# A change to a kernel

A Trainium2 kernel in raw Bass. Each change is traced through the code before it is run; then its result is given, and at the end why.

## The inputs

From the reference program:

~~~python
kernel_name = 'mk_seq_postln_d2_jaxref_r8_6058c7'
~~~

The reference program's inputs, by name, type and shape:

~~~text
L0_attn_resid: float32 [2, 2048, 128]
L0_attn_norm_w: float32 [128]
L0_attn_skip_w: float32 [256, 128]
L0_attn_in_w: float32 [256, 128]
L0_attn_conv_w: float32 [256, 1, 4]
L0_attn_conv_b: float32 [256]
L0_attn_Wd1: float32 [64, 256]
L0_attn_Wd2_w: float32 [256, 64]
L0_attn_Wd2_b: float32 [256]
L0_attn_WB: float32 [16, 256]
L0_attn_WC: float32 [16, 256]
L0_attn_A_log: float32 [256, 16]
L0_attn_W_D: float32 [256]
L0_attn_out_w: float32 [128, 256]
L0_ffn_weight: float32 [128, 128]
L0_ffn_bias: float32 [128]
L0_ffn_delta_w: float32 [128, 4]
L0_ffn_delta_act: float32 [1]
L1_attn_ln_gamma: float32 [128]
L1_attn_ln_beta: float32 [128]
L1_attn_Wq: float32 [128, 1024]
L1_attn_Wk: float32 [128, 1024]
L1_attn_Wv: float32 [128, 1024]
L1_attn_Wo: float32 [1024, 128]
L1_ffn_router_w: float32 [128, 8]
L1_ffn_router_b: float32 [8]
L1_ffn_sw1: float32 [128, 256]
L1_ffn_sb1: float32 [256]
L1_ffn_sw2: float32 [256, 128]
L1_ffn_sb2: float32 [128]
L1_ffn_rw1: float32 [8, 128, 256]
L1_ffn_rb1: float32 [8, 256]
L1_ffn_rw2: float32 [8, 256, 128]
L1_ffn_rb2: float32 [8, 128]
~~~

## The kernel

This version passes the check below. Parts that the changes do not touch are left out, as marked.

~~~python
from contextlib import ExitStack
import numpy as np
import concourse.bass as bass
from concourse import mybir
F32 = mybir.dt.float32
F32R = mybir.dt.float32r
BF16 = mybir.dt.bfloat16
U32 = mybir.dt.uint32
ALU = mybir.AluOpType
ACT = mybir.ActivationFunctionType
X_AXIS = mybir.AxisListType.X
P = 128
BANK = 512
BATCH, SEQ, D = 2, 2048, 128
TILES = SEQ // P
CHUNKS = SEQ // BANK
TPC = BANK // P
E, N, DDELTA, TAPS = 256, 16, 64, 4
EH = E // P
WINDOW = 512
# ... lines 21 to 25 left out
HEADS, DH = 16, 64
PAIRS = HEADS // 2
# ... lines 28 to 35 left out
    for _ in dims:
# ... lines 37 to 48 left out
    def sbuf(self, name, shape, dt=F32):
        return self.ctx.enter_context(self.nc.sbuf_tensor(name + self.tag, shape, dt))
# ... lines 51 to 68 left out
def layer_norm_dve(nc, dve, st, x, tiles, six, two, stat, var_ready, rstd_rough, factors, turn, done):
    shift, ss, y, t = (stat[:, i, 0:tiles] for i in range(4))
# ... lines 71 to 106 left out
    st.link(nc.vector.tensor_reduce(amax, x, X_AXIS, ALU.max, apply_absolute_value=True))
# ... lines 108 to 121 left out
def build(nc, ins, out):
    x_mid = [nc.dram_tensor(f"x_mid_{i}", (BATCH, SEQ, D), F32, kind="Internal").ap() for i in range(2)]
    with Phase(nc) as ph:
# ... lines 125 to 128 left out
        psum = ph.ctx.enter_context(nc.psum_tensor("psum", [P, 8 * BANK], F32))
# ... lines 130 to 146 left out
        with Phase(nc) as late:
            experts = expert_weights(late, ins, experts_loaded)
            tail = attention_tail(late)
            phase2(nc, ins, x_mid[0], x_mid[1], experts, tail, **shared)
            phase3(nc, ins, x_mid[0], x_mid[1], out, experts, tail, **shared)
def banks(psum, first, count=1, parts=P):
    return psum[0:parts, first * BANK:(first + count) * BANK]
def tokens(x, b, c):
    return x[bass.ds(b, 1), c * BANK:(c + 1) * BANK, :].rearrange("a (t p) d -> p (a t) d", p=P)
def phase1(nc, ins, x_out, ident, ident_bf, ones, exponent, psum):
    with Phase(nc) as ph:
# ... lines 158 to 185 left out
        with Phase(nc) as su, nc.Block() as block:
# ... lines 187 to 211 left out
            def _(act):
                for dst, src in loads[1::2]:
                    act.dma_start(dst, src).then_inc(weights, 16)
# ... lines 215 to 251 left out
            def _(pe):
                pe.wait_ge(w_quantised, 1)
                nc.tensor.transpose(psum[:, 0:D], qw[:, 0, :], ident[:]).then_inc(w_turned, 1)
# ... lines 255 to 269 left out
def mixer_inputs(nc, ph, ins, b, m):
# ... lines 271 to 277 left out
    with Phase(nc) as su, nc.Block() as block:
        delta_hid = su.sbuf("delta_hid", [P, SEQ])
        big = su.sbuf("big", [P, len(units), PIECE])
        loaded, step, var_ready, rstd_rough, normed, turned, xn_ready = (
            su.sem(s) for s in "loaded step var_ready rstd_rough normed turned xn_ready".split())
        conv_psum, conv_done, in_psum, tapped, tap_silu, skip_psum, skip_done = (
            su.sem(s) for s in "conv_psum conv_done in_psum tapped tap_silu skip_psum skip_done".split())
        bcd_psum, hid_done, d2_psum, abs_done, pos_done, soft, act_step, rows_done, rows_stored = (
            su.sem(s) for s in "bcd_psum hid_done d2_psum abs_done pos_done soft act_step rows_done rows_stored".split())
# ... lines 287 to 290 left out
        def _(sp):
            for c in range(CHUNKS):
                sp.dma_start(resid[:, c * TPC:(c + 1) * TPC, :], tokens(ins["resid"], b, c)).then_inc(loaded, 16)
# ... lines 294 to 300 left out
        def _(dve):
# ... lines 302 to 306 left out
            nc.vector.tensor_scalar(ss, ss, 1.0 / D, EPS, ALU.mult, ALU.add).then_inc(var_ready, 1)
# ... lines 308 to 421 left out
def mixer_scan(nc, m):
# ... lines 423 to 433 left out
    with Phase(nc) as su:
# ... lines 435 to 441 left out
        (cleared, c_turned, c_copied, a_ready, fed_ready, scanned, carried, turned, taken, summed, drained, turned_back,
         gated) = (su.sem(s) for s in (
            "cleared c_turned c_copied a_ready fed_ready scanned carried turned taken summed drained turned_back gated").split())
        b_loaded = [su.sem(f"b_loaded{k}") for k in range(ROWS)]
        carries = N * (WINDOWS - 1)
        with nc.Block() as block:
# ... lines 448 to 528 left out
            def _(pe):
# ... lines 530 to 532 left out
                def turn(i):
                    pe.wait_ge(scanned, EH * (i + 1))
                    for j in range(2):
# ... lines 536 to 540 left out
                        for k in range(2):
                            at = (2 * j + k) * P
# ... lines 543 to 545 left out
                def begin_sums(w):
# ... lines 547 to 551 left out
                    for j in range(2):
                        nc.tensor.matmul(sum_bank(j), zeros[:, 0:P], zeros[:], start=True, stop=False)
                        for k in range(2):
                            at = w * WINDOW + (2 * j + k) * P
# ... lines 556 to 585 left out
def mixer_output(nc, x_out, b, m):
    resid, work, dx, out_wT, stat, gain_act, ffn_parts, bias_parts, ones_bf, psum, ident_bf, six, two = (
        m[k] for k in "resid work dx out_wT stat gain_act ffn_parts bias_parts ones_bf psum ident_bf six two".split())
    with Phase(nc) as su:
# ... lines 590 to 594 left out
        projected, step, act_step, var_ready, rstd_rough, factors, normed, normed_act = (
            su.sem(s) for s in "projected step act_step var_ready rstd_rough factors normed normed_act".split())
        quantised, turned, turned_sb, multiplied, stored = (
            su.sem(s) for s in "quantised turned turned_sb multiplied stored".split())
        norm = (var_ready, rstd_rough, factors)
        HALF = TILES // 2
        with nc.Block() as block:
# ... lines 602 to 626 left out
            def _(dve):
                st = Steps(dve, step)
                flat = lambda ap: ap.rearrange("p t d -> p (t d)")
# ... lines 630 to 654 left out
            def _(sp):
                for c in range(CHUNKS):
                    sp.wait_ge(normed, HALF + (c + 1) * TPC // 2)
                    sp.wait_ge(normed_act, HALF + (c + 1) * TPC // 2)
                    sp.dma_start(tokens(x_out, b, c), resid[:, c * TPC:(c + 1) * TPC, :]).then_inc(stored, 16)
# ... lines 660 to 664 left out
                for turn in (1, 2):
                    layer_norm_act(nc, act, st, resid, TILES, stat, *norm, turn, normed_act)
        nc.all_engine_barrier(sems_to_clear=sem_range(su.sems))
# ... lines 668 to 675 stand in the diff
        stat = ph.sbuf("stat2", [P, 4, TILES])
        six = ph.sbuf("six2", [P, TILES, 6])
        two = ph.sbuf("two2", [P, TILES, 2])
# ... lines 679 to 684 left out
        q_main = ph.sbuf("q_main", [P, 2, SEQ], F32R)
# ... lines 686 to 689 left out
        shift = ph.sbuf("shift", [P, 2 * TPC, 64], BF16)
        common = {k: x for k, x in locals().items() if k not in ("nc", "x_in", "x_out", "ins", "ph", "experts", "tail")}
        common.update(tail)
        with Phase(nc) as su:
            zero_one = su.sbuf("zero_one", [P, 2])
            loaded, filled, cleared, step = (su.sem(s) for s in ("loaded", "filled", "cleared", "step"))
            with nc.Block() as block:
# ... lines 697 to 702 left out
                def _(pool):
                    nc.gpsimd.memset(experts["down_b"][:], 0.0).then_inc(cleared, 1)
                    nc.gpsimd.memset(shift[:], 0.0).then_inc(cleared, 1)
# ... lines 706 to 723 left out
def attention_input(nc, ins, x_in, b, m):
    xaT, attnT, stat, six, two, gamma, beta, psum, ident, w_qkv, w_o = (
        m[k] for k in "xaT attnT stat six two gamma beta psum ident w_qkv w_o".split())
    with Phase(nc, f"_{b}") as su:
        xa = su.sbuf("xa", [P, TILES, D])
        loaded, step, act_step, var_ready, rstd_rough, factors, normed, normed_act, turned, turned_sb, weights = (
            su.sem(s) for s in "loaded step act_step var_ready rstd_rough factors normed normed_act turned turned_sb weights".split())
        with nc.Block() as block:
            @block.sync
            def _(sp):
                for c in range(CHUNKS):
                    sp.dma_start(xa[:, c * TPC:(c + 1) * TPC, :], tokens(x_in, b, c)).then_inc(loaded, 16)
                for pair in range(2):
                    for i, w in enumerate(("Wq", "Wk", "Wv")):
                        sp.dma_start(w_qkv[:, pair, i, :], ins[w][:, pair * P:(pair + 1) * P]).then_inc(weights, 16)
                    sp.dma_start(w_o[:, pair, :], ins["Wo"][pair * P:(pair + 1) * P, :]).then_inc(weights, 16)
                sp.wait_ge(weights, 128)
            @block.vector
            def _(dve):
# ... lines 743 to 746 left out
                for c in range(CHUNKS):
                    dve.wait_ge(turned, c + 1)
                    nc.vector.tensor_scalar(xaT[:, b, c * BANK:(c + 1) * BANK], banks(psum, c), gamma[:, 0:1], beta[:, 0:1],
# ... lines 750 to 756 left out
            def _(pe):
                for c in range(CHUNKS):
                    pe.wait_ge(normed, (c + 1) * TPC // 2)
                    pe.wait_ge(normed_act, (c + 1) * TPC // 2)
                    for j in range(TPC):
                        last = nc.tensor.transpose(psum[:, c * BANK + j * P:c * BANK + (j + 1) * P], xa[:, c * TPC + j, :], ident[:])
# ... lines 763 to 782 stand in the diff
def hi(h):
    return slice(64 * h, 64 * h + 64)
def piece(c):
    return slice(c * BANK, (c + 1) * BANK)
def find_max(nc, to, q, k, c, n):
    j, quarter = n // CHUNKS, n % CHUNKS
    for h in range(2):
        last = nc.tensor.matmul(to[h], q[hi(h), c * BANK + j * P:c * BANK + (j + 1) * P],
                                k[hi(h), piece(quarter)], start=True, stop=True)
    return last
def read_max(nc, quarters, max_banks, n):
    return nc.vector.reduce_max(quarters[:, :, n], max_banks.rearrange("p (h k) -> p h k", h=2), X_AXIS)
def make_shift(nc, st, quarters, maxima, shift):
    each = quarters.rearrange("p h (j k) -> p (h j) k", k=CHUNKS)
    st.mark(nc.vector.tensor_reduce(maxima, each, X_AXIS, ALU.max, negate=True))
# ... lines 798 to 805 left out
def project(nc, dst, w, xaT, i):
# ... lines 807 to 811 left out
    for j in range(TPC):
        for h in range(2):
            at = (c * TPC + j) * P + 64 * h
# ... lines 815 to 819 left out
def attention_first(nc, b, m, experts):
    xaT, w_qkv, w_o, v, k_main, k_rest, q_main, q_rest, row_shift, quarters, shift, ident_bf, psum = (
        m[k] for k in "xaT w_qkv w_o v k_main k_rest q_main q_rest row_shift quarters shift ident_bf psum".split())
    with Phase(nc, f"_{b}") as su:
# ... lines 824 to 834 left out
        with nc.Block() as block:
            if experts is not None:
                @block.sync
                def _(sp):
                    for dst, src in experts["loads"]:
                        sp.dma_start(dst, src).then_inc(experts["loaded"], 16)
            @block.tensor
            def _(pe):
                def projection(i):
# ... lines 844 to 848 left out
                    project(nc, banks(psum, i % 4), w_qkv[:, 0], xaT[:, b], i).then_inc(proj_psum, 1)
                for i in range(CHUNKS + 1):
                    projection(i)
                for s, (c, n) in enumerate(steps):
                    pe.wait_ge(rounded, CHUNKS + 1 + c)
# ... lines 854 to 860 left out
                turn_shift(nc, banks(psum, 0), shift, ident_bf).then_inc(shift_psum, 1)
            @block.gpsimd
            def _(pool):
                for i in range(BY_V, 2 * CHUNKS):
                    pool.wait_ge(rounded, i + 1)
# ... lines 866 to 869 left out
            def _(act):
                for i in range(2 * CHUNKS):
                    main = km if i < CHUNKS else qm
                    act.wait_ge(proj_psum, i + 1)
                    nc.scalar.copy(main[:, piece(i % CHUNKS)], banks(psum, i % 4)).then_inc(rounded, 1)
# ... lines 875 to 881 left out
                for h in range(2):
                    at = 64 * h
                    nc.scalar.copy(row_shift[at:at + 2, 0, :], psum[at:at + 2, 0:BANK]).then_inc(shift_read, 1)
                act.wait_ge(rounded, 2 * CHUNKS)
# ... lines 886 to 888 left out
            def _(dve):
                st = Steps(dve, step)
                for i in range(BY_V):
                    dve.wait_ge(rounded, i + 1)
                    rest_part(nc.vector, banks(psum, i % 4), km, kr, i).then_inc(rest_done_v, 1)
                dve.wait_ge(rest_done_v, BY_V)
                for s, (c, n) in enumerate(steps):
                    dve.wait_ge(max_psum, s + 1)
                    read_max(nc, quarters[:, c % 2], max_banks(s), n).then_inc(max_read, 1)
                    if s == PAIR_MAXES - 1:
                        dve.wait_ge(max_read, PAIR_MAXES)
                        make_shift(nc, st, quarters[:, 0], maxima[:], shift).then_inc(shift_ready, 1)
                dve.wait_ge(max_read, len(steps))
        nc.all_engine_barrier(sems_to_clear=sem_range(su.sems))
def hand_out_banks(psum, turns, count, max_units, uses, at_turn):
    free = {n: 0.0 for n in SHARED_BANKS}
    holder, bank_of, in_front = {}, {}, {}
    now, vector, scalar = 0.0, 0.0, 0.0
    far = float("inf")
    def take(item):
# ... lines 909 to 911 left out
        now = max(now, free[n])
# ... lines 913 to 937 left out
    def use(i, place):
        nonlocal now
        if (i, place) in at_turn:
            k = at_turn[i, place]
            n = take(("use", k))
            now += SUPPOSED["use"]
            free[n] = now + SUPPOSED["hold"].get(uses[k][0], OTHER_HOLD)
    for u in range(LEAD_S):
        for _ in score_steps(u):
            pass
    for i in turns:
        first = i * TURN
        steps = (step for u in range(first + LEAD_S, min(first + LEAD_S + TURN, count)) for step in score_steps(u))
        for n in range(MAX_AT[-1] + 1):
# ... lines 952 to 966 stand in the diff
    GC, NEXT = ALL_PAIRS * CHUNKS, PAIRS * CHUNKS
    batch_of = lambda g: g // NEXT
    jobs = [("input", c, NEXT - 10 + c) for c in range(CHUNKS)] + [("output", c, NEXT - 1 + c) for c in range(CHUNKS)]
    job_at = {start: j for j, (_, _, start) in enumerate(jobs)}
    units = [(g, kt) for g in range(GC) for kt in range(KT)]
    turns = range(GC * TURNS)
# ... lines 973 to 1001 stand in the diff
        two_t = su.sbuf("two_t", [P, len(jobs), TPC, 2])
        factors = su.sbuf("factors", [P, len(jobs), 4, TPC])
        x_loaded, residual_loaded, stats_step, stats_done, var_ready, rough, refined, pool_step, tok_normed, tok_copied, tok_added, stored = (
# ... lines 1005 to 1016 stand in the diff
            return [t[:, g // CHUNKS % 2] for t in tensors]
        with nc.Block() as block:
            @block.sync
# ... lines 1020 to 1031 stand in the diff
                    if pair == PAIRS:
                        for c in range(CHUNKS):
                            sp.wait_ge(tok_normed, CHUNKS + c + 1)
                            sp.dma_start(tokens(x_out, 0, c), tok[:, c]).then_inc(stored, 16)
                    sp.wait_ge(use_full, use_of["out", CHUNKS * pair + CHUNKS - 1] + 1)
                    sp.dma_start(w_o[:, to, :], ins["Wo"][cols, :]).then_inc(out_weight, 16)
                    sp.wait_ge(out_weight, 16 * (pair + 1))
                sp.wait_ge(stored, 16 * CHUNKS)
            @block.tensor
            def _(pe):
                def wait_for_bank(item):
                    if item not in in_front:
                        return
                    what, at, *half = in_front[item]
                    if what == "score":
                        pe.wait_ge(p_ready, 2 * at + half[0] + 1)
# ... lines 1048 to 1054 stand in the diff
                def maxes(u):
                    if u not in max_units:
# ... lines 1057 to 1062 stand in the diff
                def score_steps(u):
                    g, kt = units[u]
                    km, kr, qm, qr = buffers(g, k_main, k_rest, q_main, q_rest)
                    keys, cols = slice(kt * P, (kt + 1) * P), piece(g % CHUNKS)
                    terms = [(km[:, keys], qm[:, cols]), (km[:, keys], qr[:, cols]), (kr[:, keys], qm[:, cols]),
                             (row_ones[:], row_shift[:, g % 2, :])]
                    for i, (left, right) in enumerate(terms):
# ... lines 1070 to 1072 left out
                        if i == 3 and kt == 0 and g:
# ... lines 1074 to 1080 left out
                def values(u):
                    g, kt = units[u]
                    vv, = buffers(g, v)
                    pe.wait_ge(p_ready, 2 * (u + 1))
                    if kt == 0 and g:
                        pe.wait_ge(o_copied, g)
                    for h in range(2):
                        last = nc.tensor.matmul(o_bank[hi(h), :], vv[:, kt, hi(h)], p[:, u % LIVE, h, :],
# ... lines 1089 to 1095 stand in the diff
                        pe.wait_ge(tok_normed, g + 1)
                        for j in range(TPC):
                            last = nc.tensor.transpose(bank[:, j * P:(j + 1) * P], tok[:, g, j, :], ident[:])
                    elif what == "output":
                        pe.wait_ge(freed_by_vector, freed(use_of["out", NEXT - CHUNKS + g]))
                        for j in range(TPC):
                            last = nc.tensor.transpose(bank[:, j * P:(j + 1) * P], attnT[:, (g * TPC + j) * P:(g * TPC + j + 1) * P], ident[:])
                    elif what == "den":
                        pe.wait_ge(added_g, (g + 1) * adds)
                        for h in range(2):
                            last = nc.tensor.matmul(bank[hi(h), :], ones[:, 0:64], den_g[:, g % 2, h, :], start=True, stop=True)
                    elif what == "out":
                        pe.wait_ge(o_ready, g + 1)
                        if g // CHUNKS >= 2 and g % CHUNKS == 0:
                            pe.wait_ge(out_weight, 16 * (g // CHUNKS - 1))
                        for h in range(2):
                            last = nc.tensor.matmul(bank[hi(h), :], w_o[:, g // CHUNKS % 2, hi(h)], o_raw[:], start=True, stop=True)
                    elif what == "shift":
                        pe.wait_ge(shift_ready, g + 1)
                        last = turn_shift(nc, bank, shift, ident_bf)
                    else:
                        w, = buffers(g + CHUNKS, w_qkv)
                        if g >= CHUNKS and g % CHUNKS == 0 and what == 0:
                            pe.wait_ge(weights, 48 * (g // CHUNKS))
                        last = project(nc, bank, w, xaT[:, batch_of(g + CHUNKS)], projection(what, g))
                    last.then_inc(use_full, 1)
# ... lines 1122 to 1124 left out
                for i in turns:
                    first = i * TURN
                    ahead = range(first + LEAD_S, min(first + LEAD_S + TURN, len(units)))
                    steps = (step for u in ahead for step in score_steps(u))
                    for n in range(MAX_AT[-1] + 1):
# ... lines 1130 to 1146 stand in the diff
                    act.wait_ge(use_full, k + 1)
                    if what == "den":
                        if g:
                            act.wait_ge(o_ready, g)
                        nc.scalar.activation(rec[:], bank, ACT.Ln).then_inc(rec_step, 1)
                        act.wait_ge(rec_step, g + 1)
                        nc.scalar.activation(rec[:], rec[:], ACT.Exp, scale=-1.0).then_inc(rec_rough, 1)
                    elif what == "input":
                        nc.scalar.activation(xaT[:, 1, piece(g)], bank, ACT.Identity, scale=gamma[:, 0:1], bias=beta[:, 0:1]).then_inc(freed_by_scalar, 1)
                    elif what == "output":
                        nc.scalar.copy(tok[:, g].rearrange("p t d -> p (t d)"), bank).then_inc(tok_copied, 1)
                        act.wait_ge(tok_copied, g + 1)
                        nc.scalar.nop().then_inc(freed_by_scalar, 1)
                    elif what == "shift":
                        for h in range(2):
                            at = 64 * h
                            nc.scalar.copy(row_shift[at:at + 2, (g + 1) % 2, :], bank[at:at + 2, :]).then_inc(shift_read, 1)
                        act.wait_ge(shift_read, 2 * (g + 1))
                        nc.scalar.nop().then_inc(freed_by_scalar, 1)
                    else:
                        i = projection(what, g)
                        if i < 2 * CHUNKS:
                            main, = buffers(g + CHUNKS, k_main if i < CHUNKS else q_main)
                            nc.scalar.copy(main[:, piece(i % CHUNKS)], bank).then_inc(rounded, 1)
                        else:
                            vv, = buffers(g + CHUNKS, v)
                            c = i % CHUNKS
                            nc.scalar.copy(vv[:, c * TPC:(c + 1) * TPC, :].rearrange("p t d -> p (t d)"),
                                           bank).then_inc(freed_by_scalar, 1)
                def copy_outputs(g):
                    act.wait_ge(pv_done, (g + 1) * KT)
                    if g:
                        act.wait_ge(use_full, use_of["out", g - 1] + 1)
                    nc.scalar.copy(o_raw[:], o_bank).then_inc(o_copied, 1)
                def weigh(u):
                    act.wait_ge(s_psum, u + 1)
# ... lines 1183 to 1189 stand in the diff
                    var, root = (factors[:, j, k, :] for k in range(2))
                    act.wait_ge(var_ready, j + 1)
                    nc.scalar.activation(root, var, ACT.Ln).then_inc(rough, 1)
# ... lines 1193 to 1198 left out
                        last = nc.scalar.activation(tok[:, c, t, :], tok[:, c, t, :], ACT.Identity, scale=factors[:, j, 1, t:t + 1],
                                                    bias=factors[:, j, 3, t:t + 1])
                    last.then_inc(tok_normed, 1)
# ... lines 1202 to 1222 stand in the diff
                st = Steps(pool, pool_step)
                def variance(j):
                    pool.wait_ge(stats_done, j + 1)
# ... lines 1226 to 1235 left out
                def add_residual(c):
                    pool.wait_ge(tok_copied, c + 1)
# ... lines 1238 to 1248 stand in the diff
                        first = flat(p[:, (u - 1) % LIVE])
                    else:
                        pool.wait_ge(added_g, n)
# ... lines 1252 to 1258 stand in the diff
                    if kt == 4 and NEXT - 2 <= g < NEXT - 2 + CHUNKS:
                        add_residual(g - (NEXT - 2))
                pool.wait_ge(added_g, n)
            @block.vector
# ... lines 1263 to 1269 stand in the diff
                    dve.wait_ge(rounded, 2 * CHUNKS * (g // CHUNKS) + i + 1)
                    to_main, to_rest = buffers(g + CHUNKS, main, rest)
                    rest_part(nc.vector, bank, to_main, to_rest, i).then_inc(freed_by_vector, 1)
                def invert(k):
                    g, bank = uses[k][1], bank_of["use", k]
                    dve.wait_ge(rec_rough, g + 1)
                    st.link(nc.vector.tensor_tensor(bank, rec[:], bank, ALU.mult))
                    nc.vector.scalar_tensor_tensor(bank, bank, -2.0, rec[:], ALU.add, ALU.mult).then_inc(rec_ready, 1)
                def normalise(k):
                    g, bank = uses[k][1], bank_of["use", k]
                    dve.wait_ge(rec_ready, g + 1)
                    dve.wait_ge(o_copied, g + 1)
                    nc.vector.scalar_tensor_tensor(o_raw[:], o_raw[:], -1.0, bank, ALU.mult, ALU.mult).then_inc(o_ready, 1)
# ... lines 1283 to 1289 stand in the diff
                    if g % NEXT < CHUNKS:
# ... lines 1291 to 1296 stand in the diff
                        dve.wait_ge(x_loaded, 16 * CHUNKS)
                    else:
# ... lines 1299 to 1308 left out
                for i in turns:
                    g = i // TURNS
                    for u in range(i * TURN, (i + 1) * TURN):
                        if u in max_units:
                            to, n = max_step(*units[u])
                            dve.wait_ge(max_psum, u + 1)
# ... lines 1315 to 1342 stand in the diff
def expert_weights(ph, ins, loaded):
    up_w = ph.sbuf("up_w", [P, ALL, HID])
    down_w = ph.sbuf("down_w", [P, ALL, HH, D])
    up_b = ph.sbuf("up_b", [P, ALL, HH])
    down_b = ph.sbuf("down_b", [P, D])
# ... lines 1348 to 1360 left out
def phase3(nc, ins, x_attn, x_in, out, experts, tail, ident, ident_bf, ones, exponent, psum):
    up_w, down_w, up_b, down_b, router_w, router_b, loads, weights_loaded = (
        experts[k] for k in "up_w down_w up_b down_b router_w router_b loads loaded".split())
    with Phase(nc) as ph:
# ... lines 1365 to 1369 left out
        x = ph.sbuf("x3", [P, 2, TPC, D])
# ... lines 1371 to 1373 left out
        mixed = ph.sbuf("mixed", [P, 2, TPC, D])
        part = ph.sbuf("part", [P, 2, TPC, D])
        work = ph.sbuf("work3", [P, TPC, D])
# ... lines 1377 to 1379 left out
        weight = ph.sbuf("weight", [P, 2, TPC, ALL])
        weightT = ph.sbuf("weightT", [P, 2, BANK])
# ... lines 1382 to 1389 stand in the diff
        DEN_AT, RECIPROCALS_AT, NORMALISE_AT, OUT_AT = (0, 1), ((0, 1), (0, 2)), (0, 3), (0, 4)
        TURN_AT = {(0, 5): 0, (0, 6): 1, (2, 5): 2, (2, 6): 3}
# ... lines 1392 to 1395 left out
        with Phase(nc) as su:
            (loaded, order_made, cleared, step, turned, turned_sb, split, x_split, main_ready, rest_ready, logits, biased, exped, weighted, w_turned, w_turned_sb,
             up_psum, hid_ready, down_psum, down_read, summed, centred, squared, var_ready, rstd_rough, normed, stored, den_made, o_ready, out_made, out_added, residual_loaded, piece_turned, piece_read, tail_var,
             tail_rough, tail_normed, tail_stored) = (
                su.sem(s) for s in (
                    "loaded order_made cleared step turned turned_sb split x_split main_ready rest_ready logits biased exped weighted w_turned w_turned_sb up_psum "
                    "hid_ready down_psum down_read summed centred squared var_ready rstd_rough normed stored den_made o_ready out_made "
                    "out_added residual_loaded piece_turned piece_read tail_var tail_rough tail_normed tail_stored").split())
# ... lines 1404 to 1406 left out
            with nc.Block() as block:
                @block.sync
                def _(sp):
                    def load(u):
                        sp.dma_start(x[:, u % 2], tokens(x_in, u // CHUNKS, u % CHUNKS)).then_inc(loaded, 16)
# ... lines 1412 to 1414 left out
                    for c in range(CHUNKS):
                        sp.dma_start(residual[:, c], tokens(x_attn, 1, c)).then_inc(residual_loaded, 16)
                    for u in range(GROUPS):
# ... lines 1418 to 1425 left out
                        sp.dma_start(tokens(out, u // CHUNKS, u % CHUNKS), mixed[:, u % 2]).then_inc(stored, 16)
                        if u + 2 < GROUPS or u == GROUPS - 1:
                            sp.wait_ge(stored, 16 * (u + 1))
                        if u in (1, 3):
                            sp.wait_ge(tail_normed, u + 1)
                            for c in (u - 1, u):
                                sp.dma_start(tokens(x_in, 1, c), residual[:, c]).then_inc(tail_stored, 16)
                @block.tensor
                def _(pe):
# ... lines 1435 to 1441 left out
                    def attention_rest(at):
# ... lines 1443 to 1448 left out
                        if at == OUT_AT:
                            pe.wait_ge(o_ready, 1)
# ... lines 1451 to 1453 left out
                        if at in TURN_AT:
                            c = TURN_AT[at]
                            pe.wait_ge(turned_sb, at[0] + 2)
# ... lines 1457 to 1471 left out
                    def up(k):
# ... lines 1473 to 1478 left out
                        if e == 0:
                            pe.wait_ge(split, u + 1)
# ... lines 1481 to 1525 left out
                def _(act):
                    def copy_x(u):
# ... lines 1528 to 1530 left out
                        nc.scalar.copy(x_main[:, u % 2], turn_bank).then_inc(split, 1)
# ... lines 1532 to 1563 left out
                def _(dve):
# ... lines 1565 to 1592 left out
                    def centre(u):
# ... lines 1594 to 1596 left out
                        nc.vector.tensor_tensor(m, m, spread(mean, D), ALU.subtract).then_inc(centred, 1)
                    def variance(u):
                        dve.wait_ge(squared, u + 1)
                        st.link(nc.vector.reduce_sum(ss, work[:], X_AXIS))
                        nc.vector.tensor_scalar(ss, ss, 1.0 / D, EPS, ALU.mult, ALU.add).then_inc(var_ready, 1)
                    def scale(u):
                        dve.wait_ge(rstd_rough, u + 1)
                        newton(nc, st, y, ss, t)
                        nc.vector.tensor_tensor(mixed[:, u % 2], mixed[:, u % 2], spread(y, D), ALU.mult).then_inc(normed, 1)
                    def rest_of_x(u):
                        dve.wait_ge(split, u + 1)
# ... lines 1608 to 1617 left out
                    def attention_rest(at):
# ... lines 1619 to 1623 left out
                        if at == NORMALISE_AT:
                            st.wait()
                            nc.vector.tensor_tensor(o_raw[:], o_raw[:], rec[:], ALU.mult).then_inc(o_ready, 1)
                        if at == OUT_AT:
                            dve.wait_ge(out_made, 1)
                            nc.vector.tensor_tensor(attnT[:, piece(CHUNKS - 1)], attnT[:, piece(CHUNKS - 1)], small_bank, ALU.add).then_inc(out_added, 1)
                        if at in TURN_AT:
                            c = TURN_AT[at]
                            dve.wait_ge(residual_loaded, 16 * CHUNKS)
# ... lines 1633 to 1646 left out
                        if at in FINISH_AT:
                            c = FINISH_AT[at]
                            tiles = slice(c * TPC, (c + 1) * TPC)
                            if c % 2 == 0:
                                pair = slice(c * TPC, (c + 2) * TPC)
# ... lines 1652 to 1668 left out
                    for k, (u, e) in enumerate(steps):
                        dve.wait_ge(down_psum, k + 1)
                        src = down_bank(k).rearrange("p (t d) -> p t d", d=D)
                        if e < ALL - 1:
# ... lines 1673 to 1675 left out
                            nc.vector.tensor_tensor(part[:, e % 2], src, spread(weight[:, u % 2, :, e], D), ALU.mult).then_inc(down_read, 1)
                        else:
                            dve.wait_ge(summed, EXPERTS * (u + 1))
                            nc.vector.tensor_tensor(mixed[:, u % 2], mixed[:, u % 2], src, ALU.add).then_inc(down_read, 1)
# ... lines 1680 to 1750 left out
~~~

## The check

Each version is built for the chip and then run in the instruction-level simulator with its race detector on. The run must end, and the outputs must be finite and agree with the reference within bounds. A version can fail by a data race, a semaphore race, a deadlock, NaN or inf, wrong values, a read of memory that it has not written, or a refusal by the build. The simulator fills memory that was never written with NaN and refuses most reads of bytes that still belong to an earlier tile.

## Change 1, to the kernel above

~~~diff
--- before.py
+++ after.py
@@ -668,8 +668,7 @@
 def attention_tail(ph):
     return dict(
         attnT=ph.sbuf("attnT", [P, SEQ]), w_o=ph.sbuf("w_o", [P, 2, D]), o_raw=ph.sbuf("o_raw", [P, BANK]),
-        den_g=ph.sbuf("den_g", [P, 2, 2, BANK]), den_v=ph.sbuf("den_v", [P, 2, BANK]), rec=ph.sbuf("rec", [P, BANK]),
-        residual=ph.sbuf("residual", [P, CHUNKS, TPC, D]))
+        den_g=ph.sbuf("den_g", [P, 2, 2, BANK]), den_v=ph.sbuf("den_v", [P, 2, BANK]), rec=ph.sbuf("rec", [P, BANK]))
 def phase2(nc, ins, x_in, x_out, experts, tail, ident, ident_bf, ones, exponent, psum):
     with Phase(nc) as ph:
         xaT = ph.sbuf("xaT", [P, BATCH, SEQ])
@@ -763,20 +762,23 @@
                     last.then_inc(turned, 1)
         nc.all_engine_barrier(sems_to_clear=sem_range(su.sems))
 KT = TILES
-LIVE = 10
+LIVE = 12
 PAIR_MAXES = TPC * CHUNKS
-AHEAD = 6
+AHEAD = 8
 SHIFT_MADE_AT = PAIR_MAXES - AHEAD
-TURN = 4
+TURN = 8
 TURNS = KT // TURN
 LEAD_S = 2
-USES_AT = {(0, "before"): 0, (0, "behind"): "values", (1, "before"): "den", (2, "before"): "out",
-           (2, "behind"): "shift", (3, "before"): 1}
+USES_AT = {(0, 0): (0, "vector"), (0, 4): ("den", "vector"), (0, 6): ("values", "scalar"), (0, TURN): ("shift", "scalar"),
+           (1, 0): ("out", "vector"), (1, 4): (1, "vector")}
+JOBS_AT = (TURNS - 1, TURN)
+PLACES = range(TURN + 1)
+SUMMED = (8, 9)
 SHARED_BANKS = (0, 1, 2, 3, 5, 6, 7)
 VALUES_BANK = 4
 SUPPOSED = dict(begin=2, scores=2.6, maxima=3, values=3.7, use=4, hold={0: 14, 1: 14, "den": 22, "out": 7})
 OTHER_HOLD = 7
-MAX_AT = (0, 5, 11, 16)
+MAX_AT = (0, 4, 9, 13, 18, 23, 27, 32)
 def max_step(g, kt):
     n = (kt + AHEAD) % PAIR_MAXES
     return (g + 1 if kt < SHIFT_MADE_AT else g + 2), n
@@ -952,15 +954,16 @@
             if n in MAX_AT:
                 maxes(first + MAX_AT.index(n))
             next(steps, None)
-        use(i, "before")
-        now += TURN * SUPPOSED["values"]
-        use(i, "behind")
+        for place in PLACES:
+            use(i, place)
+            if place < TURN:
+                now += SUPPOSED["values"]
     return bank_of, in_front
 def attention_pairs(nc, ins, x_in, x_out, m):
     xaT, attnT, w_qkv, w_o, v, k_main, k_rest, q_main, q_rest, ones, ident_bf, psum = (
         m[k] for k in "xaT attnT w_qkv w_o v k_main k_rest q_main q_rest ones ident_bf psum".split())
     row_shift, row_ones, quarters, shift = (m[k] for k in "row_shift row_ones quarters shift".split())
-    o_raw, den_g, den_v, rec, residual = (m[k] for k in "o_raw den_g den_v rec residual".split())
+    o_raw, den_g, den_v, rec = (m[k] for k in "o_raw den_g den_v rec".split())
     stat, gamma, beta, ident = (m[k] for k in "stat gamma beta ident".split())
     assert BATCH == 2
     ALL_PAIRS = BATCH * PAIRS
@@ -973,29 +976,32 @@
     uses = []
     for i in turns:
         g = i // TURNS
-        for place in ("before", "behind"):
-            what = USES_AT.get((i % TURNS, place))
-            if (i % TURNS, place) == (TURNS - 1, "behind"):
+        for place in PLACES:
+            what, reader = USES_AT.get((i % TURNS, place), (None, None))
+            if (i % TURNS, place) == JOBS_AT:
                 if NEXT - 9 <= g < NEXT - 9 + CHUNKS:
-                    uses.append(("input", g - (NEXT - 9), i, place))
+                    uses.append(("input", g - (NEXT - 9), i, place, "scalar"))
                 elif NEXT - 3 <= g < NEXT - 3 + CHUNKS:
-                    uses.append(("output", g - (NEXT - 3), i, place))
+                    uses.append(("output", g - (NEXT - 3), i, place, "scalar"))
             elif what in ("den", "out"):
                 if g:
-                    uses.append((what, g - 1, i, place))
+                    uses.append((what, g - 1, i, place, reader))
             elif what == "shift":
                 if g + 1 < GC:
-                    uses.append((what, g, i, place))
+                    uses.append((what, g, i, place, reader))
             elif what is not None and g + CHUNKS < GC:
-                uses.append((what, g, i, place))
-    at_turn = {(i, place): k for k, (what, g, i, place) in enumerate(uses)}
-    use_of = {(what, g): k for k, (what, g, i, place) in enumerate(uses)}
+                uses.append((what, g, i, place, reader))
+    at_turn = {(i, place): k for k, (what, g, i, place, reader) in enumerate(uses)}
+    use_of = {(what, g): k for k, (what, g, i, place, reader) in enumerate(uses)}
+    uses_of = lambda i: [at_turn[i, place] for place in PLACES if (i, place) in at_turn]
     projection = lambda what, g: 2 * CHUNKS + g % CHUNKS if what == "values" else 2 * (g % CHUNKS) + what
     max_units = [u for u, (g, kt) in enumerate(units) if max_step(g, kt)[0] < GC]
-    adds = KT - 1
+    adds = KT - 2
+    added_with = lambda kt: max(kt, 1) if kt < SUMMED[0] else kt - 1
+    by_vector = lambda g, kt: g == GC - 1 and kt >= BY_VECTOR
     BY_VECTOR = KT // 2
     bank_of, in_front = hand_out_banks(psum, turns, len(units), max_units, uses, at_turn)
-    freed = lambda k: sum(place == uses[k][3] for *_, place in uses[:k + 1])
+    freed = lambda k: sum(reader == uses[k][4] for *_, reader in uses[:k + 1])
     with Phase(nc) as su:
         tok = su.sbuf("tok", [P, CHUNKS, TPC, D])
         six_t = su.sbuf("six_t", [P, TPC, 6])
@@ -1005,12 +1011,15 @@
             su.sem(s) for s in (
                 "x_loaded residual_loaded stats_step stats_done var_ready rough refined pool_step tok_normed tok_copied tok_added stored").split())
         p = su.sbuf("p", [P, LIVE, 2, BANK])
+        pair_sum = den_v
+        residual = xaT[:, 0].rearrange("p (c t d) -> p c t d", t=TPC, d=D)
         maxima = su.sbuf("maxima", [P, 2 * TPC])
         (weights, out_weight, step, max_psum, max_read, shift_ready, shift_read, s_psum, p_ready, pv_done, added_g,
-         o_copied, rec_rough, rec_step, rec_ready, o_ready, rounded, use_full, freed_by_vector, freed_by_scalar) = (
+         o_copied, rec_rough, rec_step, rec_ready, o_ready, rounded, use_full, freed_by_vector, freed_by_scalar,
+         pair_done) = (
             su.sem(s) for s in (
                 "weights out_weight step max_psum max_read shift_ready shift_read s_psum p_ready pv_done added_g "
-                "o_copied rec_rough rec_step rec_ready o_ready rounded use_full freed_by_vector freed_by_scalar").split())
+                "o_copied rec_rough rec_step rec_ready o_ready rounded use_full freed_by_vector freed_by_scalar pair_done").split())
         o_bank = banks(psum, VALUES_BANK)
         flat = lambda t: t.rearrange("p h q -> p (h q)")
         def buffers(g, *tensors):
@@ -1020,12 +1029,13 @@
             def _(sp):
                 for c in range(CHUNKS):
                     sp.dma_start(tok[:, c], tokens(x_in, 1, c)).then_inc(x_loaded, 16)
-                for c in range(CHUNKS):
-                    sp.dma_start(residual[:, c], tokens(x_in, 0, c)).then_inc(residual_loaded, 16)
                 for pair in range(ALL_PAIRS - 2):
                     to, cols = pair % 2, slice((pair + 2) % PAIRS * P, ((pair + 2) % PAIRS + 1) * P)
                     if pair:
                         sp.wait_ge(use_full, use_of[1, CHUNKS * pair - 1] + 1)
+                    if pair == PAIRS - 1:
+                        for c in range(CHUNKS):
+                            sp.dma_start(residual[:, c], tokens(x_in, 0, c)).then_inc(residual_loaded, 16)
                     for i, w in enumerate(("Wq", "Wk", "Wv")):
                         sp.dma_start(w_qkv[:, to, i, :], ins[w][:, cols]).then_inc(weights, 16)
                     sp.wait_ge(weights, 48 * (pair + 1))
@@ -1048,7 +1058,7 @@
                         return
                     if what == "max":
                         pe.wait_ge(max_read, 2 * at + half[0] + 1)
-                    elif uses[at][3] == "before":
+                    elif uses[at][4] == "vector":
                         pe.wait_ge(freed_by_vector, freed(at))
                     else:
                         pe.wait_ge(freed_by_scalar, freed(at))
@@ -1057,6 +1067,8 @@
                         return
                     to, n = max_step(*units[u])
                     k, q = buffers(to, k_main, q_main)
+                    if n == 0 and to >= CHUNKS:
+                        pe.wait_ge(rounded, 2 * CHUNKS * (to // CHUNKS - 1) + CHUNKS + to % CHUNKS + 1)
                     for h in range(2):
                         wait_for_bank(("max", u, h))
                     find_max(nc, [bank_of["max", u, h] for h in range(2)], q, k, to % CHUNKS, n).then_inc(max_psum, 1)
@@ -1089,7 +1101,7 @@
                                                 start=(kt == 0), stop=(kt == KT - 1))
                     last.then_inc(pv_done, 1)
                 def use(k):
-                    what, g, _, _ = uses[k]
+                    what, g, *_ = uses[k]
                     bank = bank_of["use", k]
                     wait_for_bank(("use", k))
                     if what == "input":
@@ -1130,17 +1142,16 @@
                         if n in MAX_AT:
                             maxes(first + MAX_AT.index(n))
                         next(steps, None)
-                    if (i, "before") in at_turn:
-                        use(at_turn[i, "before"])
-                    for u in range(first, first + TURN):
-                        values(u)
-                    if (i, "behind") in at_turn:
-                        use(at_turn[i, "behind"])
+                    for place in PLACES:
+                        if (i, place) in at_turn:
+                            use(at_turn[i, place])
+                        if place < TURN:
+                            values(first + place)
             @block.scalar
             def _(act):
                 nc.scalar.preload_act_table_set(EXP_LN)
                 def read_use(k):
-                    what, g, _, _ = uses[k]
+                    what, g, *_ = uses[k]
                     bank = bank_of["use", k]
                     if what == "out":
                         return
@@ -1183,7 +1194,10 @@
                     if u >= LIVE:
                         act.wait_ge(pv_done, u - LIVE + 1)
                         old_g, old_kt = units[u - LIVE]
-                        act.wait_ge(added_g, old_g * adds + max(old_kt, 1))
+                        if old_kt in SUMMED:
+                            act.wait_ge(pair_done, old_g + 1)
+                        else:
+                            act.wait_ge(added_g, old_g * adds + added_with(old_kt))
                     for h in range(2):
                         nc.scalar.activation(p[:, u % LIVE, h, :], bank_of["score", u, h], ACT.Exp, scale=float(DH) ** -0.5).then_inc(p_ready, 1)
                 def rough_root(j):
@@ -1202,21 +1216,22 @@
                 for u in range(LEAD_S):
                     weigh(u)
                 for i in turns:
-                    if (i - 1, "behind") in at_turn:
-                        read_use(at_turn[i - 1, "behind"])
+                    if (i - 1, TURN) in at_turn:
+                        read_use(at_turn[i - 1, TURN])
                     if i and i % TURNS == 0:
                         copy_outputs(i // TURNS - 1)
                     for u in range(i * TURN + LEAD_S, min((i + 1) * TURN + LEAD_S, len(units))):
                         weigh(u)
-                    if (i, "before") in at_turn:
-                        read_use(at_turn[i, "before"])
-                    if i % TURNS == 2 and i // TURNS in job_at:
+                    if i % TURNS == 1 and i // TURNS in job_at:
                         rough_root(job_at[i // TURNS])
-                    if i % TURNS == 2 and i // TURNS - 1 in job_at:
+                    if i % TURNS == 1 and i // TURNS - 1 in job_at:
                         normalise_tokens(job_at[i // TURNS - 1])
+                    for k in uses_of(i):
+                        if uses[k][3] < TURN:
+                            read_use(k)
                 copy_outputs(GC - 1)
                 act.wait_ge(o_copied, GC)
-                act.wait_ge(freed_by_scalar, sum(place == "behind" for *_, place in uses))
+                act.wait_ge(freed_by_scalar, sum(reader == "scalar" for *_, reader in uses))
             @block.gpsimd
             def _(pool):
                 n = 0
@@ -1238,11 +1253,15 @@
                     pool.wait_ge(residual_loaded, 16 * CHUNKS)
                     nc.gpsimd.tensor_tensor(tok[:, c], tok[:, c], residual[:, c], ALU.add).then_inc(tok_added, 1)
                 for u, (g, kt) in enumerate(units):
-                    if kt == 0 or (g == GC - 1 and kt >= BY_VECTOR):
+                    if kt in (0, SUMMED[0]) or by_vector(g, kt):
                         continue
                     sums = flat(den_g[:, g % 2])
-                    src = flat(p[:, u % LIVE])
-                    pool.wait_ge(p_ready, 2 * (u + 1))
+                    if kt == SUMMED[1]:
+                        src = flat(pair_sum[:])
+                        pool.wait_ge(pair_done, g + 1)
+                    else:
+                        src = flat(p[:, u % LIVE])
+                        pool.wait_ge(p_ready, 2 * (u + 1))
                     if kt == 1:
                         if g >= 2:
                             pool.wait_ge(use_full, use_of["den", g - 2] + 1)
@@ -1252,7 +1271,7 @@
                         first = sums
                     nc.gpsimd.tensor_tensor(sums, first, src, ALU.add).then_inc(added_g, 1)
                     n += 1
-                    if kt == 6 and g in job_at:
+                    if kt == 10 and g in job_at:
                         variance(job_at[g])
                     if kt == 1 and g - 1 in job_at:
                         refine(job_at[g - 1])
@@ -1263,7 +1282,7 @@
             def _(dve):
                 st = Steps(dve, step)
                 def take_rest(k):
-                    what, g, _, _ = uses[k]
+                    what, g, *_ = uses[k]
                     bank = bank_of["use", k]
                     i = projection(what, g)
                     main, rest = (k_main, k_rest) if i < CHUNKS else (q_main, q_rest)
@@ -1283,7 +1302,7 @@
                     dve.wait_ge(o_ready, g + 1)
                     nc.vector.nop().then_inc(freed_by_vector, 1)
                 def add_outputs(k):
-                    what, g, _, _ = uses[k]
+                    what, g, *_ = uses[k]
                     bank = bank_of["use", k]
                     cols = piece(g % CHUNKS)
                     dve.wait_ge(use_full, k + 1)
@@ -1291,6 +1310,13 @@
                         nc.vector.tensor_copy(attnT[:, cols], bank).then_inc(freed_by_vector, 1)
                     else:
                         nc.vector.tensor_tensor(attnT[:, cols], attnT[:, cols], bank, ALU.add).then_inc(freed_by_vector, 1)
+                def add_pair(g):
+                    at = g * KT + SUMMED[0]
+                    dve.wait_ge(p_ready, 2 * (at + 2))
+                    if g:
+                        dve.wait_ge(added_g, (g - 1) * adds + added_with(SUMMED[1]))
+                    two_tiles = p[:, at % LIVE:at % LIVE + 2].rearrange("p k h q -> p (h q) k")
+                    nc.vector.reduce_sum(flat(pair_sum[:]), two_tiles, X_AXIS).then_inc(pair_done, 1)
                 def statistics(j):
                     what, c, _ = jobs[j]
                     if what == "input":
@@ -1315,28 +1341,34 @@
                             for h in range(2):
                                 nc.vector.reduce_max(quarters[:, to % 2, h, n:n + 1], bank_of["max", u, h],
                                                      X_AXIS).then_inc(max_read, 1)
-                    k = at_turn.get((i, "before"))
-                    if k is not None and uses[k][0] == "out":
-                        add_outputs(k)
-                    elif k is not None and uses[k][0] == "den":
-                        invert(k)
-                        normalise(k)
-                    elif k is not None:
-                        take_rest(k)
-                    if i % TURNS == SHIFT_MADE_AT // TURN and g + 1 < GC:
+                    if i % TURNS == (SHIFT_MADE_AT - 1) // TURN and g + 1 < GC:
                         dve.wait_ge(max_read, 2 * (g * KT + SHIFT_MADE_AT))
                         if g:
                             dve.wait_ge(use_full, use_of["shift", g - 1] + 1)
                         make_shift(nc, st, quarters[:, (g + 1) % 2], maxima[:], shift).then_inc(shift_ready, 1)
+                    for k in uses_of(i):
+                        what, reader = uses[k][0], uses[k][4]
+                        if reader != "vector":
+                            continue
+                        if what == "out":
+                            add_outputs(k)
+                        elif what == "den":
+                            invert(k)
+                            normalise(k)
+                        else:
+                            take_rest(k)
+                    if i % TURNS == 0 and not by_vector(g, SUMMED[0]):
+                        add_pair(g)
                     if i % TURNS == 0 and g in job_at:
                         statistics(job_at[g])
                     if g == GC - 1:
                         for u in range(i * TURN, (i + 1) * TURN):
                             if units[u][1] > BY_VECTOR:
+                                dve.wait_ge(added_g, (GC - 2) * adds + added_with(SUMMED[1]))
                                 dve.wait_ge(p_ready, 2 * (u + 1))
                                 first = flat(p[:, (u - 1) % LIVE]) if units[u][1] == BY_VECTOR + 1 else flat(den_v[:])
                                 st.link(nc.vector.tensor_tensor(flat(den_v[:]), first, flat(p[:, u % LIVE]), ALU.add))
-                dve.wait_ge(freed_by_vector, sum(place == "before" for *_, place in uses))
+                dve.wait_ge(freed_by_vector, sum(reader == "vector" for *_, reader in uses))
         nc.all_engine_barrier(sems_to_clear=sem_range(su.sems))
 ALL = EXPERTS + 1
 GROUPS = BATCH * CHUNKS
@@ -1382,8 +1414,8 @@
         col = ph.sbuf("col", [P, 2, TPC])
         hid = ph.sbuf("hid", [P, 2, HH, BANK])
         W_TURN_AT, X_TURN_AT, ROUTE_AT, SHARE_AT = 2, 3, 5, 7
-        attnT, w_o, o_raw, den_g, den_v, rec, residual = (
-            tail[k] for k in "attnT w_o o_raw den_g den_v rec residual".split())
+        attnT, w_o, o_raw, den_g, den_v, rec = (tail[k] for k in "attnT w_o o_raw den_g den_v rec".split())
+        residual = ph.sbuf("residual", [P, CHUNKS, TPC, D])
         six = ph.sbuf("six_o", [P, TILES, 6])
         two = ph.sbuf("two_o", [P, TILES, 2])
         stat_o = ph.sbuf("stat_o", [P, 4, TILES])
~~~

### Trace

**Step 1. Hunks in order.**
- `attention_tail` drops `residual` (4·4·128·4 = 8192 B per partition).
- Constants change: LIVE 12, AHEAD 8, so SHIFT_MADE_AT is 8; TURN 8, so TURNS is 2; `USES_AT` is keyed by (turn, place) and carries a reader; SUMMED is (8, 9); `MAX_AT` has eight entries.
- `hand_out_banks` and PE walk PLACES 0..8.
- `uses` gains a fifth field; `adds` is 14; `added_with`, `by_vector` and `freed` by reader are new or altered.
- `pair_sum = den_v`, `residual` becomes a view of `xaT[:, 0]`, and semaphore `pair_done` is added.
- SP moves the residual load to pair 7.
- `maxes` gains a wait on `rounded`; `weigh` gains a wait on `pair_done`.
- ACT, Pool and DVE are reordered, and `add_pair` is added.
- phase3 allocates `residual` itself.

**Step 2. Space and shapes.** `p` grows by 2·2·512·4 = 8192 B, which the tail gives back in phase2. In phase3 the 8192 B only move from the outer scope to the inner one. `xaT[:, 0]` is [P, 2048] F32, and 4·4·128 = 2048, so `residual[:, c]` is [P, 4, 128], the shape that `tokens` yields. Net growth is zero.

**Step 3. Is `xaT[:, 0]` still being read when the residual DMA lands?** PAIRS = 8, NEXT = 32, GC = 64. Projections of use g read `xaT[:, batch_of(g + CHUNKS)]`, so batch 0 ends at g = 27. For each g PE issues what 0 (turn 0, place 0), "values" (0, 6), then 1 (turn 1, place 4). At pair 7 SP has waited for `use_of[1, 27] + 1`, whose increment sits on the last such matmul. The Trainium skill's TensorE page states that matmuls complete in program order, so every earlier reader is done. The "input" job writes only `xaT[:, 1, ...]`. Pool reads after `residual_loaded, 16 * CHUNKS`, first at g = 30, kt 4. Before pair 7 SP waits for out 27, issued at g = 28, so the load is early enough. No conflict remains here.

**Step 4. Does the count of `added_g` agree?** Pool skips kt 0 and 8, so it adds at kt 1..7 and 9..15: 14 = `adds`. `added_with`: kt 0→1, 7→7, 9→8, 15→14. At kt 9 the source is `pair_sum`, holding tiles 8 and 9, so all 16 tiles are counted once. For g = 63, Pool adds kt 1..7 only, and DVE sums 8..15 into `den_v`, starting with tiles 8+9 at kt 9. Each total is complete.

**Step 5. `add_pair`.** Slots are (16g+8) mod 12: g=0 gives 8, g=1 gives 0, g=2 gives 4, then 8 again. The slice of two never wraps. Its input is [P, 1024, 2] F32 and its output [P, 1024], both in SBUF, a legal free-axis reduction. It waits for `p_ready` 2(at+2), so tiles 8 and 9 are written.

Overwriting `pair_sum` waits for `(g - 1) * adds + added_with(9)`, that is, Pool's kt 9 of g−1. Before DVE reuses `den_v` at g = 63 it waits for 62·14+8, Pool's read for g = 62. Slot reuse in `weigh` waits for `pair_done, old_g + 1`; the largest u, 1023, has old unit 1011 = (63, 3), so the absent `pair_done` of g = 63 is never asked for.

**Step 6. Could these waits form a circle?** ACT in turn 2g weighs 16g+2..16g+9, so kt 8 and 9 are ready in the turn where DVE runs `add_pair(g)`. The weigh of 16g+4 needs `pair_done` g, made in DVE turn 2g−2. The weigh of 16g+9 needs `pv_done` up to unit 16g−3, consumed by PE values in turn 2g−1, and `added_g` of (g−1, 13). In turn 2g+1, units 16g+10..17 need old kt 14, 15 and then 0..5, which precede Pool's kt 9. DVE does the turn's uses before `add_pair`; these need ACT reads that follow ACT's weighs, and those weighs need only older sums. No cycle appears.

**Step 7. The shift and the maxima.** In turn 2g, kt 0..7 give n = 8..15 of g+1; turn 2g+1 gives n = 0..7 of g+2. DVE's test is `(8 - 1) // 8 = 0`, so the shift is made in turn 2g after 2(16g+8) `max_read` increments, two per unit. Max units run without a hole through (62, 7), which covers g = 62. PE's "shift" at place 8 of turn 2g waits for `shift_ready, g + 1`; ACT reads it first in turn 2g+1, where PE issues score (g+1, 0) late. `make_shift` now precedes DVE's uses, so PE never waits on a later DVE item. The first 8 maxima of g = 1 come from `attention_first`, whose `steps` are left out.

**Step 8. Are the maxima's operands ready?** For to = 4 (g = 2, turn 5) all key chunks (i 0..3) and Q0 (i = 4) are needed. The added wait is `rounded` ≥ 0+4+0+1 = 5, exactly i = 4, copied by ACT in turn 4. For to = 5 it is 6, copied in turn 5 and asked for in turn 7; for to = 32, 56+5, asked for in turn 61 and produced at g = 30, turn 60. Counts rise in i order because use 0 precedes use 1.

**Step 9. Bank release by reader.** Vector uses are 0, den, out and 1; each makes one `freed_by_vector` increment, and DVE takes them in place order. Scalar uses are values, shift, input and output; ACT reads (i−1, 8) at a turn's start and then places below 8, again list order. `freed` counts by the same field. `hand_out_banks` takes items in PE's order of scores and maxima, then uses between values. Every holder is released by an ACT or DVE action that depends on no later PE instruction: den through ACT's Ln and Exp and `o_copied`, issued earlier in that turn.

**Step 10. Jobs.** Pool's `variance` at kt 10 waits for DVE statistics of turn 2g; ACT's `rough_root` in turn 2g+1 follows the weigh of kt 10. `normalise_tokens` at turn 2g+1 precedes ACT's reads, and PE's "input" at place 8 of that turn waits for `tok_normed`. "output" at g = 29+c waits for out 28+c, issued at place 0 of the same turn; its copy starts the next turn, before Pool's kt 4 add at g = 30+c. The chain closes without a circle.

**Step 11. Double buffers.** At g = 4p, place 6, V of pair p+1 reuses the slot of pair p−1, whose last values ran in turn 8p−1. `w_qkv` is reloaded after use 1, still the last projection of its g. `take_rest` of Q0 is in turn 8p−4, ahead of the shift handshake of 8p−2 and of score (4p, 0).

**Step 12. Weighing.** No fault was found. The riskiest new access is `residual` over `xaT[:, 0]`, closed by `sp.wait_ge(use_full, use_of[1, CHUNKS * pair - 1] + 1)`; next is `pair_sum`, closed by the `added_g` wait in `add_pair`. The left-out lines of `score_steps`, `project` and `hand_out_banks` leave some doubt. The forecast is a pass.

Verdict before the run: it passes the check (chance of passing: 82 in 100).

### Result

The version passed the check. It also gave the right result on a Trainium2 chip.

## Why change 1 passed

A near version failed with a data race:

~~~text
RaceCondition: Single-core race (core 0)
READ(q_main) without proper synchronization with prior op WRITE(q_main) which is Activation instruction #1016, but this READ is only synchronized with Activation instructions through #1015.
Prior Instruction I-24348 : ACT TensorCopy wait:S[use_full]>=11 out=[dt.float32r@q_main_set+2048:[[4096, 128], [1, 512]]] in=[dt.float32@psum_set:[[4096, 128], [1, 512]]]  update:S[rounded]++1
[cut]
~~~

From that version to this one:

~~~diff
--- before.py
+++ after.py
@@ -1068,4 +1068,6 @@
                     to, n = max_step(*units[u])
                     k, q = buffers(to, k_main, q_main)
+                    if n == 0 and to >= CHUNKS:
+                        pe.wait_ge(rounded, 2 * CHUNKS * (to // CHUNKS - 1) + CHUNKS + to % CHUNKS + 1)
                     for h in range(2):
                         wait_for_bank(("max", u, h))
~~~

The easiest place to break is the first maximum of each new `to`. With AHEAD 8, `n` is 0 at kt 8. For `to` = 4 that is unit (2, 8) in turn 5, and it reads K quarter 0 and Q chunk 0 of buffer 1. ACT copies that Q chunk for use (0, g = 2), i = 4, read in turn 4 after that turn's weighs. `pe.wait_ge(rounded, 2 * CHUNKS * (to // CHUNKS - 1) + CHUNKS + to % CHUNKS + 1)` gives 5, the increment of that very copy; copies arrive in i order on ACT's FIFO queue.

The near version lacks only this wait. Its message fits: `q_main_set+2048` with 512 columns is buffer 1, chunk 0, and `use_full` >= 11 is k = 10, that use. PE is ordered only through ACT #1015, likely the last weigh of turn 4, seen through a score bank's `p_ready`; the copy is #1016. The message cuts off the reader, likely `find_max` for `to` = 4.

The earlier kernel printed no such wait; with TURN 4 and AHEAD 6 a bank hand-over through `take_rest`, which waits on `rounded`, likely covered it (not run in isolation).

The trace in hindsight. Step 8 decided it: the counts 5, 6 and 61 (56+5) recount correctly, and the near version fails on exactly the access that step closes, though step 12 ranked `residual` as riskiest.

Step 10 is false in "`normalise_tokens` at turn 2g+1" under that step's g: a job started at g is normalised in turn 2g+3, as `job_at[i // TURNS - 1]` shows. For the job at g = 22 that is turn 47, where PE's "input" stands at place 8, so the conclusion holds.

Step 7 rested partly on the left-out `steps` in `attention_first`. The pass settles that doubt and those on `score_steps`, `project` and `hand_out_banks` for the checker, and the right result on the chip agrees.

To carry over. When a change moves look-ahead reads relative to the copies that produce their operands, find for each first read what orders it after the producing copy, such as a wait that the copy's own increment meets. A bank hand-over may order the reader only up to the instruction before it.
